# A change to a kernel

A Trainium2 kernel in raw Bass. Each change is traced through the code before it is run; then its result is given, and at the end why.

## The inputs

From the reference program:

~~~python
kernel_name = 'mk_perceiver_d1_seqx_r4_0b481d'
~~~

The reference program's inputs, by name, type and shape:

~~~text
x: float32 [4, 256, 256]
ctx_1024: float32 [4, 4096, 256]
mask_BxS2_bf1: bool [4, 4096]
L0_xattn_Wq: float32 [256, 1024]
L0_xattn_Wk: float32 [256, 1024]
L0_xattn_Wv: float32 [256, 1024]
L0_xattn_Wo: float32 [1024, 256]
L0_xattn_inv_temp: float32 [16]
L0_attn_rby: float32 [3]
L0_attn_Wq: float32 [256, 256]
L0_attn_bq: float32 [256]
L0_attn_Wk: float32 [256, 256]
L0_attn_bk: float32 [256]
L0_attn_Wv: float32 [256, 256]
L0_attn_bv: float32 [256]
L0_attn_Wo: float32 [256, 256]
L0_attn_bo: float32 [256]
L0_attn_ln_gamma: float32 [256]
L0_attn_ln_beta: float32 [256]
L0_ffn_w_gate: float32 [704, 256]
L0_ffn_w_up: float32 [704, 256]
L0_ffn_w_down: float32 [256, 704]
~~~

## The kernel

This version passes the check below. Parts that the changes do not touch are left out, as marked.

~~~python
import math
from contextlib import ExitStack
import numpy as np
import concourse.bass as bass
from concourse import mybir
F32 = mybir.dt.float32
F32R = mybir.dt.float32r
BF16 = mybir.dt.bfloat16
I32 = mybir.dt.int32
U8 = mybir.dt.uint8
U32 = mybir.dt.uint32
ALU = mybir.AluOpType
ACT = mybir.ActivationFunctionType
AX = mybir.AxisListType
RMAX = bass.bass_isa.ReduceOp.max
P = 128
B, T, DM = 4, 256, 256
S = 4096
H, D = 16, 64
TOPK = 32
NB = 2 * H // 2 // 2
PAIRS = B * NB
TT = T // P
CH = 1024
NC = S // CH
GRP = 128
NG = S // GRP
RUN = 512
RUNS = B * S // RUN
SLOW = 8 * NG
MASKED = -1.0e30
LOWEST = -3.0e38
EPS = 1e-5
WHOLE = (3,)
SPLIT = [c for c in range(NC) if c not in WHOLE]
PARTS = 1
assert 0 in SPLIT
def lows(tile, c):
    return len(SPLIT) * tile + SPLIT.index(c) + 1
def pair_schedule():
    behind = {(1, 0): ["V0"], (1, 2): ["V1"], (1, 3): ["V2"], (2, 0): ["V3"], (2, 1): ["K0"], (2, 2): ["QO"], (2, 3): ["K1"], (3, 0): ["K2"], (3, 2): ["OP"], (3, 3): ["K3"]}
    order = []
    for j in range(4):
        for c in range(NC):
            order += [("S", j, c), ("T", j, c)]
            for what in behind.get((j, c), []):
                order.append((what, 0, 0) if what in ("QO", "OP") else (what[0], int(what[1]), 0))
    return order
ORDER = pair_schedule()
USES = len(ORDER)
assert USES % 3 == 0
PROLOGUE = [("X", c, 0) for c in range(2)] + [("Q", 0, 0)] + [("K", n, 0) for n in range(NC)]
def uses_of(g):
    def there(use):
        kind, j, _ = use
        late = (kind == "T" and j < 2) or kind == "OP"
        if g == 0:
            return not late
        if g == PAIRS - 1:
            return kind != "K"
        if g == PAIRS:
            return late or kind == "QO"
        return True
# ... lines 64 to 68 left out
INDEX = {}
# ... lines 70 to 74 left out
PLACES = list(INDEX)
for _g in range(1, PAIRS - 1):
    assert all(INDEX[(_g, u)] == INDEX[(1, u)] + (_g - 1) * USES for u in ORDER)
def use_index(g, use):
    if isinstance(g, int):
        return INDEX[(g, use)]
    return g * USES + (INDEX[(1, use)] - USES)
def occupant(g, use):
    like = g if isinstance(g, int) else 2
    g0, before = PLACES[INDEX[(like, use)] - 3]
    return (g0 - like, before), g
def use_slot(g, use):
    return INDEX[(g if isinstance(g, int) else 1, use)] % 3
def build(nc, x, ctx_t, mask, w_pack, w_out, out, **later):
    with nc.sbuf_tensor("x_sb", [P, B * TT, DM], F32) as x_sb, nc.sbuf_tensor("ident", [P, P], F32) as ident:
        with ExitStack() as ctx:
            cross_attention(nc, ctx, x, ctx_t, mask, w_pack, w_out, x_sb, ident)
        with ExitStack() as ctx:
            self_attention_and_ffn(nc, ctx, x_sb, ident, out, **later)
def cross_attention(nc, ctx, x, ctx_t, mask, w_pack, w_out, x_sb, ident):
    def sb(name, shape, dt=F32):
        return ctx.enter_context(nc.sbuf_tensor(name, shape, dt))
    def psum(name, shape, dt=F32):
        return ctx.enter_context(nc.psum_tensor(name, shape, dt))
    def sem(name):
        return ctx.enter_context(nc.semaphore(name))
    WQ, WK, WT = 0, 4 * P, 6 * P
# ... lines 102 to 185 left out
    LOOPS = PAIRS // 2
    @block.sync
    def _(sp):
        def load_weights(p):
            sp.dma_start(weights[:], w_pack[p, :, 0:WT + 2]).then_inc(weights_in, 16)
        def load_weights_v(p):
            sp.dma_start(weights_v[:], w_pack[p, :, WT + 2:]).then_inc(weights_v_in, 16)
        def load_wo(g, parity, p):
            sp.dma_start(wo_sb[:, parity, :], w_out[p]).then_inc(wo_in[parity], 16)
        def load_ctx(b, n):
            sp.dma_start(ctx_sb[:, :, n * CH:(n + 1) * CH],
                         ctx_t[b, :, :, n * CH:(n + 1) * CH].rearrange("c p s -> p c s")).then_inc(ctx_in[n], 16)
        sp.dma_start(x_sb[:], x.rearrange("b (t p) c -> p (b t) c", p=P)).then_inc(x_in, 16)
        sp.dma_start(mask_u8, mask.rearrange("b (n k) -> (b n) k", k=RUN)).then_inc(mask_in, 16)
        load_weights(0)
        for n in range(NC):
            load_ctx(0, n)
        load_weights_v(0)
        load_wo(0, 0, 0)
        sp.wait_ge(ring_full, use_index(-1, ("K", NC - 1, 0)) + 1)
        load_weights(1)
        for k in range(PAIRS):
            if k % NB == NB - 1 and k + 1 < PAIRS:
                for n in range(NC):
                    sp.wait_ge(ring_full, use_index(k, ("V", n, 0)) + 1)
                    load_ctx((k + 1) // NB, n)
            if k + 1 < PAIRS:
                sp.wait_ge(ring_full, use_index(k, ("V", NC - 1, 0)) + 1)
                load_weights_v((k + 1) % NB)
            if k + 2 < PAIRS:
                sp.wait_ge(ring_full, use_index(k, ("K", NC - 1, 0)) + 1)
                load_weights((k + 2) % NB)
            if k + 1 < PAIRS:
                sp.wait_ge(ring_full, use_index(k, ORDER[-1]) + 1)
                load_wo(k + 1, (k + 1) % 2, (k + 1) % NB)
    @block.gpsimd
    def _(pool):
        pool.memset(ident[:], 0.0).then_inc(ident_step, 1)
        pool.memset(pick[:], 0.0).then_inc(ident_step, 1)
        pool.wait_ge(ident_step, 2)
# ... lines 226 to 235 left out
        def reduce_suspect(t):
            pool.wait_ge(suspect_sent, t + 1)
            pool.tensor_tensor(suspect_twice[:], suspect[:], suspect[:], ALU.add).then_inc(suspect_step, 1)
            pool.wait_ge(suspect_step, 1)
            pool.partition_all_reduce(suspect_all[:], suspect_twice[:], P, RMAX).then_inc(suspect_step, 1)
            pool.wait_ge(suspect_step, 2)
            pool.tensor_copy(suspect_int[:, 0:1], suspect_all[:]).then_inc(suspect_step, 1)
            pool.wait_ge(suspect_step, 3)
            pool.sem_clear(suspect_step)
            pool.sem_inc(suspect_ready, 1)
        def add_output(g, row):
            pool.wait_ge(ring_free, use_index(g + 1, ("OP", 0, 0)) + 1)
            pool.tensor_tensor(row, row, o_proj[:], ALU.add).then_inc(x_added, 1)
        def x_rows(g):
            if isinstance(g, int):
                b = g // NB
                return x_sb[:, b * TT:(b + 1) * TT, :]
            return x_sb[:, bass.ds((g // NB) * TT, TT), :]
        def addition(rows, c):
            pool.tensor_tensor(pool_waited[rows, c:c + 1], ident[rows, 0:1], ident[rows, 0:1], ALU.add)
        def split_keys(g, head, c, ready):
            rows = slice(head * D, (head + 1) * D)
# ... lines 258 to 268 left out
        def split_q(g, head, ready):
            pool.wait_ge(ring_free, ready + 1)
            addition(slice(0, P), NC)
            pool.tensor_scalar(q_high[:, head], q_both[:, head], 1.0, 1.0, ALU.mult, ALU.mult).then_inc(q_high_done, 1)
            pool.wait_ge(q_high_done, 2 * g + head + 1)
            pool.tensor_tensor(q_low[:, head], q_both[:, head], q_high[:, head].bitcast(F32), ALU.subtract)\
                .then_inc(q_split, 1)
            pool.wait_ge(q_split, 2 * g + head + 1)
# ... lines 277 to 324 left out
    def _(dve):
        steps = [0]
        def then(ins):
            steps[0] += 1
            ins.then_inc(ln_step, 1)
            dve.wait_ge(ln_step, steps[0])
        dve.memset(eps_col[:], EPS)
        dve.wait_ge(mask_in, 16)
        dve.tensor_scalar(counts, mask_u8, 0.5, None, ALU.is_lt, ALU.add, accum_out=missing[:])\
            .then_inc(missing_counted, 1)
        dve.wait_ge(ident_step, 3)
        dve.tensor_tensor(fold[:], ident[:, 0:D], ident[:, D:2 * D], ALU.add).then_inc(fold_ready, 1)
        dve.wait_ge(x_in, 16)
        for i in range(B * TT):
# ... lines 339 to 349 left out
        def group_tops(g, j, c):
            if c == 0 and not (isinstance(g, int) and g == 0 and j == 0):
                dve.wait_ge(suspect_sent, 4 * g + j)
            dve.wait_ge(ring_free, use_index(g, ("S", j, c)) + 1)
            dve.memset(waited[:, c:c + 1], 0.0)
            for k in range(c * (CH // GRP), (c + 1) * (CH // GRP)):
                last = dve.max(cand[:, 8 * k:8 * k + 8], scores[:, j % 2, k * GRP:(k + 1) * GRP])
            return last
# ... lines 358 to 360 left out
            def replaced(r):
                return dve.match_replace(cand_left[:], top[:, q, 8 * r - 8:8 * r], cand[:] if r == 1 else cand_left[:],
                                         LOWEST)
            def next_eight(r):
                return dve.max(top[:, q, 8 * r:8 * r + 8], cand_left[:])
# ... lines 366 to 398 left out
        def keep(t, q, c):
            dve.wait_ge(exp_done, 4 * t + c + 1)
            chunk = probs[:, q, c * CH:(c + 1) * CH]
            dve.scalar_tensor_tensor(out=chunk, in0=scores[:, q, c * CH:(c + 1) * CH],
                                     scalar=top[:, q, TOPK - 1:TOPK], in1=chunk, op0=ALU.is_ge, op1=ALU.mult,
                                     accum_out=part_sums[:, q, 1, c:c + 1]).then_inc(masked, 1)
        def sum_parts(t, q):
            dve.wait_ge(masked, 4 * t + NC)
            dve.tensor_reduce(row_sums[:, q, :], part_sums[:, q], AX.X, ALU.add).then_inc(sums_ready, 1)
        def divisor(t, q):
            dve.wait_ge(sums_ready, t + 1)
            dve.scalar_tensor_tensor(out=denom[:, q:q + 1], in0=row_sums[:, q, 0:1], scalar=1e-8,
                                     in1=row_sums[:, q, 1:2], op0=ALU.mult, op1=ALU.add).then_inc(denom_ready, 1)
        def inverse(t, q):
            dve.wait_ge(denom_ready, t + 1)
            dve.reciprocal(inv_denom[:, q:q + 1], denom[:, q:q + 1]).then_inc(norm_ready, 1)
        def low_turned(g, j, c):
            k = c % PARTS
            dve.wait_ge(ring_free, use_index(g, ("T", j, c)) + 1)
            dve.tensor_tensor(parts[:, k, 1, :], ring[use_slot(g, ("T", j, c))][:], parts[:, k, 0, :].bitcast(F32),
                              ALU.subtract).then_inc(turned_low, 1)
# ... lines 420 to 469 left out
    def _(act):
        act.wait_ge(ln_step, 2)
        act.activation(std, mean_var[:, :, 1:2], ACT.Sqrt, bias=eps_col[:]).then_inc(std_ready, 1)
        def copy(dst, src):
            return act.activation(dst, src, ACT.Copy)
        def take_q(slot):
            for head in range(2):
                ins = act.activation(q_both[:, head, :], ring[slot][:, head * T:(head + 1) * T], ACT.Copy,
                                     scale=weights[:, WT + head:WT + head + 1])
            return ins
        def take_kv(n, slot):
            return copy(keys[:, n * CH:(n + 1) * CH], ring[slot][:])
        for use in PROLOGUE:
# ... lines 483 to 492 left out
        def exponentials(t, q, c):
            if c == 0:
                act.wait_ge(max_ready, t + 1)
            act.activation(probs[:, q, c * CH:(c + 1) * CH], scores[:, q, c * CH:(c + 1) * CH], ACT.Exp,
                           bias=neg_max[:, q:q + 1], scale=float(D) ** -0.5,
                           accum_out=part_sums[:, q, 0, c:c + 1]).then_inc(exp_done, 1)
        def take_raw(t, j):
            act.wait_ge(pv_done, 4 * t + 4)
            copy(o_raw[:], o_acc[:, j % 2, :]).then_inc(raw_taken, 1)
        def take_output(t, j):
            head, half = j // 2, j % 2
            act.wait_ge(folded, t + 1)
            act.wait_ge(norm_ready, t + 1)
            act.activation(o_pair[:, half, head * D:(head + 1) * D], o_folded[:, j % 2, 0:D], ACT.Copy,
                           scale=inv_denom[:, j % 2:j % 2 + 1]).then_inc(o_read, 1)
        def pair(g, parity):
            first, last, left = (isinstance(g, int) and g == k for k in (0, PAIRS - 1, PAIRS))
            for use in (uses_of(g) if isinstance(g, int) else ORDER):
# ... lines 511 to 521 left out
                elif kind == "T":
                    if c in SPLIT and not (first and j == 2 and c < PARTS):
                        act.wait_ge(pv_done, 4 * (t - 2) + (c - PARTS + 1 if c >= PARTS else SPLIT[c - PARTS] - 3))
                    copy(parts[:, c % PARTS, 0, :] if c in SPLIT else probs[:, j % 2, c * CH:(c + 1) * CH],
                         ring[slot][:]).then_inc(ring_free, 1)
                elif kind in "KV":
                    if kind == "V":
                        act.wait_ge(keys_low, 8 if first else 8 * g + 4 + j + 1)
                    elif kind == "K":
                        act.wait_ge(v_low, 4 * g + j + 1)
# ... lines 532 to 559 left out
    def _(pe):
        def begin(g, use):
            index = use_index(g, use)
            if not (isinstance(index, int) and index < 3):
                pe.wait_ge(ring_free, index - 2)
                (g0, (kind, j, c)), at = occupant(g, use)
                if kind == "T" and c in SPLIT:
                    pe.wait_ge(turned_low, lows(4 * (at + g0) + j - 2, c))
        def turn_x(c, slot):
            for i in range(B * TT):
                last = pe.transpose(ring[slot][:, i * P:(i + 1) * P], xn[:, i, c * P:(c + 1) * P], ident[:])
            return last
        def project_q(g, slot):
            if isinstance(g, int):
                at = g // NB * T
            else:
                at = (g // NB) * T
            for head in range(2):
                for c in range(2):
                    w = WQ + (2 * c + head) * P
                    last = pe.matmul(ring[slot][:, head * T:(head + 1) * T],
                                     weights[:, w:w + P],
                                     xnT[:, c, bass.ds(at, T)], start=(c == 0), stop=(c == 1))
            return last
        def project_k(n, slot):
            for u in range(CH // 512):
                for c in range(2):
                    at = n * CH + u * 512
                    w = WK + c * P
                    last = pe.matmul(ring[slot][:, u * 512:(u + 1) * 512], weights[:, w:w + P],
                                     ctx_sb[:, c, at:at + 512], start=(c == 0), stop=(c == 1))
            return last
        def project_v(n, slot):
            for i in range(CH // P):
                for c in range(2):
                    at = n * CH + i * P
                    w = c * P
                    last = pe.matmul(ring[slot][:, i * P:(i + 1) * P], ctx_sb[:, c, at:at + P],
                                     weights_v[:, w:w + P], start=(c == 0), stop=(c == 1))
            return last
        def need_context(g, n):
            pe.wait_ge(ctx_in[n], (g // NB) * 16 + 16)
        pe.wait_ge(ident_step, 3)
        pe.wait_ge(xn_ready, 1)
        for use in PROLOGUE:
# ... lines 605 to 639 left out
        def add_parts(tile, j):
            pe.wait_ge(raw_taken, tile + 1)
            if not (isinstance(tile, int) and tile < 2):
                pe.wait_ge(o_read, tile - 1)
            for i in range(2):
                last = pe.matmul(o_folded[:, j % 2, 0:D], o_raw[:, i * P:(i + 1) * P], fold[:], start=(i == 0), stop=(i == 1))
            last.then_inc(folded, 1)
        def pair(g, i, parity, with_mask):
            first, last, left = (isinstance(g, int) and g == k for k in (0, PAIRS - 1, PAIRS))
            def last_chunk(j):
                multiply_values(4 * g + j - 3, (j - 3) % 4, NC - 1, g if j == 3 else g - 1,
                                use_index(g, ("T", j - 1, NC - 1)) if j else use_index(g - 1, ("T", 3, NC - 1)))
            for use in (uses_of(g) if isinstance(g, int) else ORDER):
# ... lines 653 to 663 left out
                if kind == "S":
                    head, half = j // 2, j % 2
                    b = g // NB
                    if half == 0:
                        pe.wait_ge(keys_low, 8 * g + (2 * c + head if first else 4 * head + c) + 1)
                    if half == 0 and c == 0:
                        pe.wait_ge(q_split, 2 * g + head + 1)
# ... lines 671 to 723 left out
        def all_pairs(with_mask):
            pair(0, 0, 0, with_mask)
            pair(1, 0, 1, with_mask)
            with pe.Fori(1, PAIRS // 2 - 1) as i:
                pair(2 * i, i, 0, with_mask)
                pair(2 * i + 1, i, 1, with_mask)
            pair(PAIRS - 2, PAIRS // 2 - 1, 0, with_mask)
            pair(PAIRS - 1, PAIRS // 2 - 1, 1, with_mask)
            pair(PAIRS, PAIRS // 2, 0, with_mask)
# ... lines 733 to 738 left out
I = 704
IT = -(-I // P)
FH, FD = 16, 16
FPAD = 32
QC = FH * FPAD // P
HG = 4
UNITS = TT * (FH // HG)
BLK = 16
PHASE = 0.1 * math.sin(2.0 * math.pi * 0.25)
OUT_EPS = 0.1 * math.sin(2.0 * math.pi * 0.5)
ROUND_HALF = 1.5 * 2.0 ** 22
ROUND_ONE = 1.5 * 2.0 ** 23
ROUND_TWO = 1.5 * 2.0 ** 24
TWO_PI_A = 6.28125
TWO_PI_B = float(np.float32(2.0 * math.pi - 6.28125))
TWO_PI_C = 2.0 * math.pi - 6.28125 - TWO_PI_B
PI_BELOW = 3.1415925
def head_of(u, h):
    return h * (FH // HG) + u % (FH // HG)
def self_attention_and_ffn(nc, ctx, x_sb, ident, out, sa_wq, sa_wk, sa_wv, sa_wo, sa_cols, sa_rows, rby, freqs, positions,
                           w_gate, w_up, w_down):
    def sb(name, shape, dt=F32):
        return ctx.enter_context(nc.sbuf_tensor(name, shape, dt))
    def psum(name, shape, dt=F32):
        return ctx.enter_context(nc.psum_tensor(name, shape, dt))
    def sem(name):
        return ctx.enter_context(nc.semaphore(name))
# ... lines 766 to 783 left out
    encoding = sb("encoding", [P, TT, DM])
    gate_in = sb("gate_in", [P, IT * DM])
    up_in = sb("up_in", [P, IT * DM])
    down_in = sb("down_in", [P, TT * I])
    gateT = sb("gateT", [P, 2, IT * P])
    upT = sb("upT", [P, 2, IT * P])
    downT = sb("downT", [P, IT, DM])
    WIDE = IT * DM
    qa = sb("qa", [P, WIDE])
    qb = sb("qb", [P, WIDE])
    qn = sb("qn", [P, WIDE])
    scale = sb("scale", [P, WIDE // BLK])
    inv_scale = sb("inv_scale", [P, WIDE // BLK])
    stats2 = sb("stats2", [P, TT, 6])
    mv2 = sb("mv2", [P, TT, 2])
# ... lines 799 to 808 left out
    inv_sums = sb("inv_sums", [P, TT, FH])
    eT_sb = sb("eT_sb", [P, 2, HG * TT * P])
    o_sb = sb("o_sb", [P, TT, DM])
    y_sb = sb("y_sb", [P, TT, DM])
    xf = sb("xf", [P, TT, DM])
    xfq = sb("xfq", [P, TT, DM])
    silu_sb = sb("silu_sb", [P, I])
    h_sb = sb("h_sb", [P, I])
    hq_sb = sb("hq_sb", [P, I])
    hT_sb = sb("hT_sb", [P, IT * P])
    x_out = sb("x_out", [P, TT, DM])
    logits = [psum(f"logits{i}", [P, HG * T]) for i in range(2)]
    eT_ps = psum("eT_ps", [P, HG * TT * P])
    o_ps = psum("o_ps", [P, 512])
    turn_ps = psum("turn_ps", [P, 512])
    consts_in = sem("consts_in")
    ffn_in = sem("ffn_in")
    prep_step = sem("prep_step")
    reduced_ready = sem("reduced_ready")
    encoding_ready = sem("encoding_ready")
    w_quant = sem("w_quant")
    w_turned = sem("w_turned")
    w_taken = sem("w_taken")
    dve_step = sem("dve_step")
    var_ready = sem("var_ready")
# ... lines 834 to 837 left out
    q_full, k_full, v_full = sem("q_full"), sem("k_full"), sem("v_full")
    q_taken, k_taken, v_taken = sem("q_taken"), sem("k_taken"), sem("v_taken")
    logits_full, top_ready, exp_ready = sem("logits_full"), sem("top_ready"), sem("exp_ready")
    eT_full, eT_taken, av_done = sem("eT_full"), sem("eT_taken"), sem("av_done")
    proj_full = sem("proj_full")
    gate_full, up_full, silu_ready = sem("gate_full"), sem("up_full"), sem("silu_ready")
    hq_ready, hT_full, hT_taken = sem("hq_ready"), sem("hT_full"), sem("hT_taken")
    down_full, row_done, out_done = sem("down_full"), sem("row_done"), [sem(f"out_done{i}") for i in range(TT)]
    block = ctx.enter_context(nc.Block())
    HALVES = [(0, 512), (512, I - 512)]
    def weight_turned(dst, n):
        if dst == 2:
            return downT[:, 2 * n:2 * n + 2, :].rearrange("p a c -> p (a c)")
        return (gateT, upT)[dst][:, n, :]
    WEIGHT_TURNS = [(0, 0), (0, 1), (1, 0), (1, 1), (2, 0), (2, 1), (2, 2)]
    @block.sync
    def _(sp):
        for dst, src in ((wq_sb, sa_wq), (wk_sb, sa_wk), (wv_sb, sa_wv), (wo2_sb, sa_wo), (cols, sa_cols),
                         (rows, sa_rows), (rby_sb, rby), (freqs_sb, freqs), (pos_sb, positions)):
            sp.dma_start(dst[:], src).then_inc(consts_in, 16)
        for dst, src in ((gate_in, w_gate), (up_in, w_up), (down_in, w_down)):
            sp.dma_start(dst[:], src).then_inc(ffn_in, 16)
        out_rows = out.rearrange("b (t p) c -> b p t c", p=P)
        with sp.Fori(0, B) as b:
            for half in range(TT):
                sp.wait_ge(row_done, b * TT + half + 1)
                sp.dma_start(out_rows[b, :, half, :], x_out[:, half, :]).then_inc(out_done[half], 16)
        for half in range(TT):
            sp.wait_ge(out_done[half], 16 * B)
    @block.vector
    def _(dve):
        class Chain:
            def __init__(self, sem):
                self.sem, self.n = sem, 0
            def __call__(self, ins):
                self.n += 1
                ins.then_inc(self.sem, 1)
                dve.wait_ge(self.sem, self.n)
            def restart(self):
                self.n += 1
                dve.memset(small[:], 0.0).then_inc(self.sem, 1)
                dve.wait_ge(self.sem, self.n)
                dve.sem_clear(self.sem)
        def quantise(link, dst, src, n):
            k = n // BLK
            blocks = src.rearrange("p (k e) -> p k e", e=BLK)
            def blocked(t):
                return t[:, 0:n].rearrange("p (k e) -> p k e", e=BLK)
            def spread(t):
                return t[:, 0:k].unsqueeze(2).broadcast_to((P, k, BLK))
            link(dve.tensor_reduce(scale[:, 0:k], blocks, AX.X, ALU.max, apply_absolute_value=True))
            link(dve.tensor_scalar(scale[:, 0:k], scale[:, 0:k], 1.0 / 6.0, 1e-12, ALU.mult, ALU.max))
            link(dve.reciprocal(inv_scale[:, 0:k], scale[:, 0:k]))
            link(dve.tensor_scalar(inv_scale[:, 0:k], inv_scale[:, 0:k], 1.0 - 2.0 ** -24, None, ALU.mult))
            link(dve.tensor_tensor(blocked(qn), blocks, spread(inv_scale), ALU.mult))
            link(dve.tensor_scalar(qn[:, 0:n].bitcast(U32), qn[:, 0:n].bitcast(U32), 0x7FFFFFFF, None,
                                   ALU.bitwise_and))
            link(dve.tensor_scalar(qa[:, 0:n], qn[:, 0:n], 2.0, ROUND_HALF, ALU.min, ALU.add))
            link(dve.tensor_scalar(qb[:, 0:n], qn[:, 0:n], 4.0, 2.0, ALU.min, ALU.max))
            link(dve.tensor_scalar(qb[:, 0:n], qb[:, 0:n], ROUND_ONE, ROUND_ONE + 2.0, ALU.add, ALU.subtract))
            link(dve.scalar_tensor_tensor(out=qa[:, 0:n], in0=qa[:, 0:n], scalar=ROUND_HALF, in1=qb[:, 0:n],
                                          op0=ALU.subtract, op1=ALU.add))
            link(dve.tensor_scalar(qn[:, 0:n], qn[:, 0:n], 4.0, ROUND_TWO, ALU.max, ALU.add))
            link(dve.scalar_tensor_tensor(out=qa[:, 0:n], in0=qn[:, 0:n], scalar=ROUND_TWO + 4.0, in1=qa[:, 0:n],
                                          op0=ALU.subtract, op1=ALU.add))
            link(dve.tensor_tensor(blocked(qa), blocked(qa), spread(scale), ALU.mult))
            return dve.scalar_tensor_tensor(out=dst.bitcast(U32), in0=src.bitcast(U32), scalar=0x80000000,
                                            in1=qa[:, 0:n].bitcast(U32), op0=ALU.bitwise_and, op1=ALU.bitwise_or)
        link = Chain(prep_step)
# ... lines 907 to 909 left out
        MUL, ADD = ALU.mult, ALU.add
        def weighted(dst, base, *terms):
            link(dve.memset(dst, base))
            for col, w in terms:
                link(dve.scalar_tensor_tensor(out=dst, in0=col, scalar=w, in1=dst, op0=MUL, op1=ADD))
        weighted(logit_scale[:], 1.0, (red, 0.1), (blue, 0.05), (yellow, 0.15))
        link(dve.tensor_scalar(logit_scale[:], logit_scale[:], FD ** -0.5, None, MUL))
        weighted(out_scale[:], 1.0, (yellow, OUT_EPS))
        weighted(gamma_scale[:], 1.0, (red, 0.1), (yellow, 0.05))
        weighted(eps2[:], 1.0, (blue, 0.1))
        link(dve.tensor_scalar(eps2[:], eps2[:], EPS, None, MUL))
        link(dve.tensor_scalar(rows[:, 2, :], rows[:, 2, :], gamma_scale[:], None, MUL))
        weighted(small[:], 1.0, (yellow, PHASE))
        link(dve.tensor_scalar(freqs_sb[:], freqs_sb[:], small[:], None, MUL))
        link(dve.reciprocal(freqs_sb[:], freqs_sb[:]))
        for half in range(TT):
            link(dve.tensor_scalar(angle[:, half, :], freqs_sb[:], pos_sb[:, half:half + 1], None, MUL))
        for c in range(2):
            link(dve.tensor_scalar(turns[:], angle[:], 0.5 / math.pi, 0.25 * c, MUL, ADD))
            link(dve.tensor_scalar(turns[:], turns[:], ROUND_ONE, ROUND_ONE, ADD, ALU.subtract))
            link(dve.scalar_tensor_tensor(out=reduced[:, c], in0=turns[:], scalar=-TWO_PI_A, in1=angle[:], op0=MUL, op1=ADD))
            for part in (TWO_PI_B, TWO_PI_C):
                link(dve.scalar_tensor_tensor(out=reduced[:, c], in0=turns[:], scalar=-part, in1=reduced[:, c],
                                              op0=MUL, op1=ADD))
            if c:
                link(dve.tensor_scalar(reduced[:, c], reduced[:, c], 0.5 * math.pi, None, ADD))
            link(dve.tensor_scalar(reduced[:, c], reduced[:, c], PI_BELOW, -PI_BELOW, ALU.min, ALU.max))
        dve.sem_inc(reduced_ready, 1)
        dve.wait_ge(ffn_in, 16 * 3)
        for t, n in ((gate_in, IT * DM), (up_in, IT * DM), (down_in, TT * I)):
            link(quantise(link, t[:, 0:n], t[:, 0:n], n))
            dve.sem_inc(w_quant, 1)
        dve.wait_ge(encoding_ready, 1)
        def normalise(link, dst, src, k, eps_ready=None):
            for half in range(TT):
                ins = dve.bn_stats(stats2[:, half, :], src[:, half, :])
            link(ins)
            for half in range(TT):
                ins = dve.bn_aggr(mv2[:, half, :], stats2[:, half, :])
            ins.then_inc(var_ready, 1)
            dve.wait_ge(std_done, k + 1)
            link(dve.reciprocal(rstd2[:], std2[:]))
            for half in range(TT):
                ins = dve.tensor_scalar(dst[:, half, :], src[:, half, :], mv2[:, half, 0:1], rstd2[:, half:half + 1],
                                        ALU.subtract, MUL)
            return ins
        def batch(b):
            link = Chain(dve_step)
            x_rows = x_sb[:, bass.ds(b * TT, TT), :]
            link(normalise(link, xq, x_rows, 3 * b))
            dve.tensor_tensor(xq[:], xq[:], encoding[:], ADD).then_inc(rows_ready, 1)
            dve.wait_ge(q_full, b + 1)
            for c in range(QC):
                ins = dve.tensor_scalar(q_sb[:, c, :], logits[0][:, c * T:(c + 1) * T], cols[:, 0, c:c + 1],
                                        logit_scale[:], ADD, MUL)
            ins.then_inc(q_taken, 1)
            dve.wait_ge(v_full, b + 1)
            dve.tensor_tensor(v2_sb[:], o_ps[:].rearrange("p (t c) -> p t c", c=DM),
                              rows[:, 0, :].unsqueeze(1).broadcast_to((P, TT, DM)), ADD).then_inc(v_taken, 1)
            def take_turned(u):
                dve.wait_ge(eT_full, b * UNITS + u + 1)
                if u >= 2:
                    dve.wait_ge(av_done, b * UNITS + u - 1)
                dve.tensor_copy(eT_sb[:, u % 2, :], eT_ps[:]).then_inc(eT_taken, 1)
            for u in range(UNITS):
                dve.wait_ge(logits_full, b * UNITS + u + 1)
                if u >= 2:
                    dve.wait_ge(exp_ready, b * UNITS + u - 1)
                dve.tensor_reduce(neg_top[:, u % 2, :], logits[u % 2][:].rearrange("p (h k) -> p h k", k=T), AX.X,
                                  ALU.max, negate=True).then_inc(top_ready, 1)
                if u >= 1:
                    take_turned(u - 1)
            take_turned(UNITS - 1)
            dve.wait_ge(exp_ready, (b + 1) * UNITS)
            link(dve.reciprocal(inv_sums[:], sums[:]))
            link(dve.tensor_scalar(inv_sums[:], inv_sums[:], out_scale[:], None, MUL))
            dve.wait_ge(av_done, (b + 1) * UNITS)
            dve.tensor_tensor(o_sb[:].rearrange("p t (h d) -> p (t h) d", d=FD), o_ps[:].rearrange("p (k d) -> p k d", d=FD),
                              inv_sums[:].rearrange("p t h -> p (t h)").unsqueeze(2).broadcast_to((P, TT * FH, FD)),
                              MUL).then_inc(rows_ready, 1)
            link(dve.tensor_tensor(xq[:], xq[:], rows[:, 1, :].unsqueeze(1).broadcast_to((P, TT, DM)), ADD))
            dve.wait_ge(proj_full, b + 1)
            link(dve.tensor_tensor(y_sb[:], eT_ps[:, 0:512].rearrange("p (t c) -> p t c", c=DM), xq[:], ADD))
            link(normalise(link, y_sb, y_sb, 3 * b + 1))
            link(dve.tensor_tensor(y_sb[:], y_sb[:], rows[:, 2, :].unsqueeze(1).broadcast_to((P, TT, DM)), MUL))
            link(dve.tensor_tensor(y_sb[:], y_sb[:], rows[:, 3, :].unsqueeze(1).broadcast_to((P, TT, DM)), ADD))
            link(dve.tensor_tensor(y_sb[:], y_sb[:], x_rows, ADD))
            link(normalise(link, xf, y_sb, 3 * b + 2))
            flat = "p t c -> p (t c)"
            quantise(link, xfq[:].rearrange(flat), xf[:].rearrange(flat), TT * DM).then_inc(rows_ready, 1)
            for half in range(TT):
                n = b * TT + half + 1
                dve.wait_ge(silu_ready, n)
                dve.wait_ge(up_full, n)
                link(dve.tensor_tensor(h_sb[:], silu_sb[:], logits[1][:, 0:I], MUL))
                quantise(link, hq_sb[:], h_sb[:], I).then_inc(hq_ready, 1)
                dve.wait_ge(down_full, n)
                if not isinstance(b, int):
                    dve.wait_ge(out_done[half], 16 * b)
                dve.tensor_tensor(x_out[:, half, :], o_ps[:, 0:DM], y_sb[:, half, :], ADD).then_inc(row_done, 1)
            link.restart()
        batch(0)
        with dve.Fori(1, B) as b:
            batch(b)
    @block.scalar
    def _(act):
        act.wait_ge(reduced_ready, 1)
        act.activation(encoding[:, :, 0:DM:2], reduced[:, 0], ACT.Sin)
        act.activation(encoding[:, :, 1:DM:2], reduced[:, 1], ACT.Sin).then_inc(encoding_ready, 1)
        for k, (dst, n) in enumerate(WEIGHT_TURNS):
            act.wait_ge(w_turned, k + 1)
            act.activation(weight_turned(dst, n), logits[k % 2][:, 0:IT * P] if dst < 2 else
                           logits[k % 2][:, 0:512], ACT.Copy).then_inc(w_taken, 1)
        def std(k, eps):
            act.wait_ge(var_ready, k + 1)
            act.activation(std2[:], mv2[:, :, 1], ACT.Sqrt, bias=eps[:]).then_inc(std_done, 1)
        def take_turned(k):
            act.wait_ge(turned_full, k + 1)
            act.activation(turned[:].rearrange("p c t -> p (c t)"), turn_ps[:], ACT.Copy).then_inc(turned_taken, 1)
        with act.Fori(0, B) as b:
            std(3 * b, eps1)
            take_turned(3 * b)
            act.wait_ge(k_full, b + 1)
            for c in range(QC):
                ins = act.activation(k_sb[:, c, :], logits[1][:, c * T:(c + 1) * T], ACT.Identity, bias=cols[:, 1, c:c + 1])
            ins.then_inc(k_taken, 1)
            for u in range(UNITS):
                act.wait_ge(top_ready, b * UNITS + u + 1)
                if u >= 2:
                    act.wait_ge(eT_full, b * UNITS + u - 1)
                for h in range(HG):
                    half, head = u // (FH // HG), head_of(u, h)
                    ins = act.activation(e_sb[:, u % 2, h, :], logits[u % 2][:, h * T:(h + 1) * T], ACT.Exp,
                                         bias=neg_top[:, u % 2, h:h + 1], accum_out=sums[:, half, head:head + 1])
                ins.then_inc(exp_ready, 1)
            take_turned(3 * b + 1)
            std(3 * b + 1, eps2)
            std(3 * b + 2, eps1)
            take_turned(3 * b + 2)
            for half in range(TT):
                n = b * TT + half + 1
                act.wait_ge(gate_full, n)
                act.activation(silu_sb[:], logits[0][:, 0:I], ACT.Silu).then_inc(silu_ready, 1)
                act.wait_ge(hT_full, n)
                act.activation(hT_sb[:, 0:5 * P], eT_ps[:, 0:5 * P], ACT.Copy)
                act.activation(hT_sb[0:I - 5 * P, 5 * P:6 * P], eT_ps[0:I - 5 * P, 5 * P:6 * P], ACT.Copy).then_inc(hT_taken, 1)
    @block.tensor
    def _(pe):
        for k, (dst, n) in enumerate(WEIGHT_TURNS):
            pe.wait_ge(w_quant, dst + 1)
            if k >= 2:
                pe.wait_ge(w_taken, k - 1)
            o = logits[k % 2]
            if dst < 2:
                src = (gate_in, up_in)[dst]
                for i in range(IT):
                    ins = pe.transpose(o[:, i * P:(i + 1) * P], src[:, i * DM + n * P:i * DM + (n + 1) * P], ident[:])
            else:
                for i in range(2):
                    kk = 2 * n + i
                    w = min(P, I - kk * P)
                    for r in range(TT):
                        ins = pe.transpose(o[0:w, i * DM + r * P:i * DM + (r + 1) * P],
                                           down_in[:, r * I + kk * P:r * I + kk * P + w], ident[:])
            ins.then_inc(w_turned, 1)
        pe.wait_ge(w_taken, len(WEIGHT_TURNS))
        def turn(k, src):
            pe.wait_ge(rows_ready, k + 1)
            for c in range(2):
                for half in range(TT):
                    at = c * T + half * P
                    ins = pe.transpose(turn_ps[:, at:at + P], src[:, half, c * P:(c + 1) * P], ident[:])
            ins.then_inc(turned_full, 1)
            pe.wait_ge(turned_taken, k + 1)
        def halves(half):
            return slice(half * P, (half + 1) * P)
        with pe.Fori(0, B) as b:
            turn(3 * b, xq)
            for w, o, full in ((wq_sb, logits[0], q_full), (wk_sb, logits[1], k_full)):
                for m in range(QC):
                    for c in range(2):
                        ins = pe.matmul(o[:, m * T:(m + 1) * T], w[:, c, m * P:(m + 1) * P], turned[:, c, :],
                                        start=(c == 0), stop=(c == 1))
                ins.then_inc(full, 1)
            for half in range(TT):
                for c in range(2):
                    ins = pe.matmul(o_ps[:, half * DM:(half + 1) * DM], turned[:, c, halves(half)], wv_sb[:, c, :],
                                    start=(c == 0), stop=(c == 1))
            ins.then_inc(v_full, 1)
            pe.wait_ge(q_taken, b + 1)
            pe.wait_ge(k_taken, b + 1)
            def values(u):
                pe.wait_ge(eT_taken, b * UNITS + u + 1)
                half = u // (FH // HG)
                for h in range(HG):
                    head = head_of(u, h)
                    for s in range(TT):
                        at = (h * TT + s) * P
                        ins = pe.matmul(o_ps[:, half * DM + head * FD:half * DM + (head + 1) * FD],
                                        eT_sb[:, u % 2, at:at + P], v2_sb[:, s, head * FD:(head + 1) * FD],
                                        start=(s == 0), stop=(s == TT - 1))
                ins.then_inc(av_done, 1)
            def turn_probs(u):
                pe.wait_ge(exp_ready, b * UNITS + u + 1)
                if u >= 1:
                    pe.wait_ge(eT_taken, b * UNITS + u)
                for h in range(HG):
                    for s in range(TT):
                        at = (h * TT + s) * P
                        ins = pe.transpose(eT_ps[:, at:at + P], e_sb[:, u % 2, h, s * P:(s + 1) * P], ident[:])
                ins.then_inc(eT_full, 1)
            for u in range(UNITS):
# ... lines 1122 to 1124 left out
                for h in range(HG):
                    head = head_of(u, h)
                    r = head * FPAD % P
                    ins = pe.matmul(logits[u % 2][:, h * T:(h + 1) * T], q_sb[r:r + FPAD, head * FPAD // P, halves(half)],
                                    k_sb[r:r + FPAD, head * FPAD // P, :], start=True, stop=True)
                ins.then_inc(logits_full, 1)
# ... lines 1131 to 1139 left out
            turn(3 * b + 1, o_sb)
            for half in range(TT):
                for c in range(2):
                    ins = pe.matmul(eT_ps[:, half * DM:(half + 1) * DM], turned[:, c, halves(half)], wo2_sb[:, c, :],
                                    start=(c == 0), stop=(c == 1))
            ins.then_inc(proj_full, 1)
            turn(3 * b + 2, xfq)
            for half in range(TT):
                n = b * TT + half + 1
                for w, o, full in ((gateT, logits[0], gate_full), (upT, logits[1], up_full)):
                    for at, width in HALVES:
                        for c in range(2):
                            ins = pe.matmul(o[:, at:at + width], turned[:, c, halves(half)], w[:, c, at:at + width],
                                            start=(c == 0), stop=(c == 1))
                    ins.then_inc(full, 1)
                pe.wait_ge(hq_ready, n)
                for i in range(IT):
                    w = min(P, I - i * P)
                    ins = pe.transpose(eT_ps[0:w, i * P:(i + 1) * P], hq_sb[:, i * P:i * P + w], ident[:])
                ins.then_inc(hT_full, 1)
                pe.wait_ge(hT_taken, n)
                for i in range(IT):
                    w = min(P, I - i * P)
                    ins = pe.matmul(o_ps[:, 0:DM], hT_sb[0:w, i * P:(i + 1) * P], downT[0:w, i, :],
                                    start=(i == 0), stop=(i == IT - 1))
                ins.then_inc(down_full, 1)
                pe.wait_ge(row_done, n)
def kernel(**inputs):
    import concourse.bacc as _bacc
    from concourse.bass_utils import run_bass_kernel_spmd as _run
    a = {k: np.asarray(v) for k, v in inputs.items()}
    half = P // 2
    def pair_columns(w):
        return w.reshape(2, P, NB, P).transpose(2, 1, 0, 3).reshape(NB, P, 2 * P)
    def rows_of(w):
        return w.reshape(-1, P, w.shape[1]).transpose(1, 0, 2)
    def padded_heads(w):
        w = w.reshape(FH, FD, -1)
        return np.concatenate([w, np.zeros((FH, FPAD - FD, w.shape[2]), w.dtype)], axis=1).reshape(FH * FPAD, -1)
    def across(v):
        return np.broadcast_to(v[None, ...], (P,) + v.shape)
    def padded_rows(w):
        return np.concatenate([w, np.zeros((IT * P - I, w.shape[1]), w.dtype)], axis=0)
    freqs = np.power(np.float32(10000.0), (2.0 * np.arange(0, DM, 2, dtype=np.float32) / DM).astype(np.float32))
    def twice(w):
        w = w.reshape(2, P, NB, 2, 1, half).transpose(2, 1, 0, 3, 4, 5)
        return np.broadcast_to(w, w.shape[:4] + (2, half)).reshape(NB, P, 4 * P)
    temps = np.broadcast_to(a["L0_xattn_inv_temp"].reshape(NB, 1, 2), (NB, P, 2))
    arrays = {
        "x": a["x"],
        "ctx_t": a["ctx_1024"].transpose(0, 2, 1).reshape(B, 2, P, S),
        "mask": a["mask_BxS2_bf1"].view(np.uint8),
        "w_pack": np.concatenate([twice(a["L0_xattn_Wq"]), pair_columns(a["L0_xattn_Wk"]), temps,
                                  pair_columns(a["L0_xattn_Wv"])], axis=2),
        "w_out": a["L0_xattn_Wo"].reshape(NB, P, DM),
        "sa_wq": rows_of(padded_heads(a["L0_attn_Wq"]).T),
        "sa_wk": rows_of(padded_heads(a["L0_attn_Wk"]).T),
        "sa_wv": rows_of(a["L0_attn_Wv"].T),
        "sa_wo": rows_of(a["L0_attn_Wo"].T),
        "sa_cols": np.stack([padded_heads(a[f"L0_attn_b{n}"][:, None]).reshape(QC, P).T for n in "qk"], axis=1),
        "sa_rows": across(np.stack([a["L0_attn_bv"], a["L0_attn_bo"], a["L0_attn_ln_gamma"], a["L0_attn_ln_beta"]])),
        "rby": across(a["L0_attn_rby"]),
        "freqs": across(freqs.astype(np.float32)),
        "positions": np.arange(T, dtype=np.float32).reshape(TT, P).T,
        "w_gate": rows_of(padded_rows(a["L0_ffn_w_gate"])).reshape(P, IT * DM),
        "w_up": rows_of(padded_rows(a["L0_ffn_w_up"])).reshape(P, IT * DM),
        "w_down": rows_of(a["L0_ffn_w_down"]).reshape(P, TT * I),
    }
    nc = _bacc.Bacc("TRN2", target_bir_lowering=False, num_devices=1, dynamic_dma_scratch_size=1024)
    aps = {}
    arrays = {k: np.ascontiguousarray(v) for k, v in arrays.items()}
    for name, v in arrays.items():
        aps[name] = nc.dram_tensor(name, v.shape, mybir.dt.from_np(v.dtype), kind="ExternalInput").ap()
    out = nc.dram_tensor("out", (B, T, DM), F32, kind="ExternalOutput").ap()
    build(nc, out=out, **aps)
    r = _run(nc, [arrays], core_ids=[0])
    return r.results[0]["out"]
~~~

## The check

Each version is built for the chip and then run in the instruction-level simulator with its race detector on. The run must end, and the outputs must be finite and agree with the reference within bounds. A version can fail by a data race, a semaphore race, a deadlock, NaN or inf, wrong values, a read of memory that it has not written, or a refusal by the build. The simulator fills memory that was never written with NaN and refuses most reads of bytes that still belong to an earlier tile. The race detector takes semaphore waits and drains, with what follows from them, as order. Queue order serves between TensorE's matmuls and transposes, except in the row-tile case below; on another engine it does not order a compute instruction's write after an earlier compute instruction's read, whatever the distance. It also counts as data races, when nothing orders them, two engines on one PSUM bank and 32-partition quadrant, reads included; two matmuls from different row tiles of one tiling mode into one bank and quadrant; and two Pool instructions in which different Q7 cores both read or both write the same 16 partitions, the cores being counted from each operand's start partition. A wait on an engine's compute instruction covers its earlier compute instructions. Most reads of SBUF or PSUM bytes last written under another tensor's name are refused, padding included.

## Change 1, to the kernel above

~~~diff
--- before.py
+++ after.py
@@ -812,15 +812,16 @@
     y_sb = sb("y_sb", [P, TT, DM])
     xf = sb("xf", [P, TT, DM])
     xfq = sb("xfq", [P, TT, DM])
-    silu_sb = sb("silu_sb", [P, I])
+    silu_sb = sb("silu_sb", [P, TT, I])
     h_sb = sb("h_sb", [P, I])
-    hq_sb = sb("hq_sb", [P, I])
-    hT_sb = sb("hT_sb", [P, IT * P])
+    hq_sb = sb("hq_sb", [P, TT, I])
+    hT_sb = sb("hT_sb", [P, TT, IT * P])
     x_out = sb("x_out", [P, TT, DM])
     logits = [psum(f"logits{i}", [P, HG * T]) for i in range(2)]
     eT_ps = psum("eT_ps", [P, HG * TT * P])
     o_ps = psum("o_ps", [P, 512])
     turn_ps = psum("turn_ps", [P, 512])
+    down_ps = (o_ps, turn_ps)
     consts_in = sem("consts_in")
     ffn_in = sem("ffn_in")
     prep_step = sem("prep_step")
@@ -841,6 +842,7 @@
     eT_full, eT_taken, av_done = sem("eT_full"), sem("eT_taken"), sem("av_done")
     proj_full = sem("proj_full")
     gate_full, up_full, silu_ready = sem("gate_full"), sem("up_full"), sem("silu_ready")
+    h_done = sem("h_done")
     hq_ready, hT_full, hT_taken = sem("hq_ready"), sem("hT_full"), sem("hT_taken")
     down_full, row_done, out_done = sem("down_full"), sem("row_done"), [sem(f"out_done{i}") for i in range(TT)]
     block = ctx.enter_context(nc.Block())
@@ -935,11 +937,14 @@
                 link(dve.tensor_scalar(reduced[:, c], reduced[:, c], 0.5 * math.pi, None, ADD))
             link(dve.tensor_scalar(reduced[:, c], reduced[:, c], PI_BELOW, -PI_BELOW, ALU.min, ALU.max))
         dve.sem_inc(reduced_ready, 1)
-        dve.wait_ge(ffn_in, 16 * 3)
-        for t, n in ((gate_in, IT * DM), (up_in, IT * DM), (down_in, TT * I)):
-            link(quantise(link, t[:, 0:n], t[:, 0:n], n))
-            dve.sem_inc(w_quant, 1)
-        dve.wait_ge(encoding_ready, 1)
+        def quantise_weights(link, k):
+            t = (gate_in, up_in, down_in)[k // 3]
+            blocks = (TT * I if k // 3 == 2 else IT * DM) // BLK
+            start, end = (blocks * i // 3 * BLK for i in (k % 3, k % 3 + 1))
+            dve.wait_ge(ffn_in, 16 * 3)
+            link(quantise(link, t[:, start:end], t[:, start:end], end - start))
+            if k % 3 == 2:
+                dve.sem_inc(w_quant, 1)
         def normalise(link, dst, src, k, eps_ready=None):
             for half in range(TT):
                 ins = dve.bn_stats(stats2[:, half, :], src[:, half, :])
@@ -955,9 +960,14 @@
             return ins
         def batch(b):
             link = Chain(dve_step)
+            first = isinstance(b, int)
             x_rows = x_sb[:, bass.ds(b * TT, TT), :]
             link(normalise(link, xq, x_rows, 3 * b))
+            if first:
+                dve.wait_ge(encoding_ready, 1)
             dve.tensor_tensor(xq[:], xq[:], encoding[:], ADD).then_inc(rows_ready, 1)
+            if first:
+                quantise_weights(link, 0)
             dve.wait_ge(q_full, b + 1)
             for c in range(QC):
                 ins = dve.tensor_scalar(q_sb[:, c, :], logits[0][:, c * T:(c + 1) * T], cols[:, 0, c:c + 1],
@@ -979,6 +989,8 @@
                                   ALU.max, negate=True).then_inc(top_ready, 1)
                 if u >= 1:
                     take_turned(u - 1)
+                if first:
+                    quantise_weights(link, u + 1)
             take_turned(UNITS - 1)
             dve.wait_ge(exp_ready, (b + 1) * UNITS)
             link(dve.reciprocal(inv_sums[:], sums[:]))
@@ -1001,12 +1013,16 @@
                 n = b * TT + half + 1
                 dve.wait_ge(silu_ready, n)
                 dve.wait_ge(up_full, n)
-                link(dve.tensor_tensor(h_sb[:], silu_sb[:], logits[1][:, 0:I], MUL))
-                quantise(link, hq_sb[:], h_sb[:], I).then_inc(hq_ready, 1)
-                dve.wait_ge(down_full, n)
-                if not isinstance(b, int):
+                dve.tensor_tensor(h_sb[:], silu_sb[:, half, :], logits[1][:, 0:I], MUL).then_inc(h_done, 1)
+                dve.wait_ge(h_done, n)
+                link(quantise(link, hq_sb[:, half, :], h_sb[:], I))
+                dve.sem_inc(hq_ready, 1)
+            for half in range(TT):
+                dve.wait_ge(down_full, b * TT + half + 1)
+                if not first:
                     dve.wait_ge(out_done[half], 16 * b)
-                dve.tensor_tensor(x_out[:, half, :], o_ps[:, 0:DM], y_sb[:, half, :], ADD).then_inc(row_done, 1)
+                dve.tensor_tensor(x_out[:, half, :], down_ps[half][:, 0:DM], y_sb[:, half, :], ADD)\
+                    .then_inc(row_done, 1)
             link.restart()
         batch(0)
         with dve.Fori(1, B) as b:
@@ -1016,17 +1032,20 @@
         act.wait_ge(reduced_ready, 1)
         act.activation(encoding[:, :, 0:DM:2], reduced[:, 0], ACT.Sin)
         act.activation(encoding[:, :, 1:DM:2], reduced[:, 1], ACT.Sin).then_inc(encoding_ready, 1)
-        for k, (dst, n) in enumerate(WEIGHT_TURNS):
-            act.wait_ge(w_turned, k + 1)
-            act.activation(weight_turned(dst, n), logits[k % 2][:, 0:IT * P] if dst < 2 else
-                           logits[k % 2][:, 0:512], ACT.Copy).then_inc(w_taken, 1)
+        def take_weights(*steps):
+            for k in steps:
+                dst, n = WEIGHT_TURNS[k]
+                act.wait_ge(w_turned, k + 1)
+                act.activation(weight_turned(dst, n), logits[k % 2][:, 0:IT * P] if dst < 2 else
+                               logits[k % 2][:, 0:512], ACT.Copy).then_inc(w_taken, 1)
         def std(k, eps):
             act.wait_ge(var_ready, k + 1)
             act.activation(std2[:], mv2[:, :, 1], ACT.Sqrt, bias=eps[:]).then_inc(std_done, 1)
         def take_turned(k):
             act.wait_ge(turned_full, k + 1)
             act.activation(turned[:].rearrange("p c t -> p (c t)"), turn_ps[:], ACT.Copy).then_inc(turned_taken, 1)
-        with act.Fori(0, B) as b:
+        def batch(b):
+            first = isinstance(b, int)
             std(3 * b, eps1)
             take_turned(3 * b)
             act.wait_ge(k_full, b + 1)
@@ -1043,36 +1062,48 @@
                                          bias=neg_top[:, u % 2, h:h + 1], accum_out=sums[:, half, head:head + 1])
                 ins.then_inc(exp_ready, 1)
             take_turned(3 * b + 1)
+            if first:
+                take_weights(0)
             std(3 * b + 1, eps2)
+            if first:
+                take_weights(1, 2, 3)
             std(3 * b + 2, eps1)
+            if first:
+                take_weights(4, 5, 6)
             take_turned(3 * b + 2)
             for half in range(TT):
                 n = b * TT + half + 1
                 act.wait_ge(gate_full, n)
-                act.activation(silu_sb[:], logits[0][:, 0:I], ACT.Silu).then_inc(silu_ready, 1)
-                act.wait_ge(hT_full, n)
-                act.activation(hT_sb[:, 0:5 * P], eT_ps[:, 0:5 * P], ACT.Copy)
-                act.activation(hT_sb[0:I - 5 * P, 5 * P:6 * P], eT_ps[0:I - 5 * P, 5 * P:6 * P], ACT.Copy).then_inc(hT_taken, 1)
+                act.activation(silu_sb[:, half, :], logits[0][:, 0:I], ACT.Silu).then_inc(silu_ready, 1)
+            for half in range(TT):
+                act.wait_ge(hT_full, b * TT + half + 1)
+                act.activation(hT_sb[:, half, 0:5 * P], eT_ps[:, 0:5 * P], ACT.Copy)
+                act.activation(hT_sb[0:I - 5 * P, half, 5 * P:6 * P], eT_ps[0:I - 5 * P, 5 * P:6 * P],
+                               ACT.Copy).then_inc(hT_taken, 1)
+        batch(0)
+        with act.Fori(1, B) as b:
+            batch(b)
     @block.tensor
     def _(pe):
-        for k, (dst, n) in enumerate(WEIGHT_TURNS):
-            pe.wait_ge(w_quant, dst + 1)
-            if k >= 2:
-                pe.wait_ge(w_taken, k - 1)
-            o = logits[k % 2]
-            if dst < 2:
-                src = (gate_in, up_in)[dst]
-                for i in range(IT):
-                    ins = pe.transpose(o[:, i * P:(i + 1) * P], src[:, i * DM + n * P:i * DM + (n + 1) * P], ident[:])
-            else:
-                for i in range(2):
-                    kk = 2 * n + i
-                    w = min(P, I - kk * P)
-                    for r in range(TT):
-                        ins = pe.transpose(o[0:w, i * DM + r * P:i * DM + (r + 1) * P],
-                                           down_in[:, r * I + kk * P:r * I + kk * P + w], ident[:])
-            ins.then_inc(w_turned, 1)
-        pe.wait_ge(w_taken, len(WEIGHT_TURNS))
+        def turn_weights():
+            for k, (dst, n) in enumerate(WEIGHT_TURNS):
+                pe.wait_ge(w_quant, dst + 1)
+                if k >= 2:
+                    pe.wait_ge(w_taken, k - 1)
+                o = logits[k % 2]
+                if dst < 2:
+                    src = (gate_in, up_in)[dst]
+                    for i in range(IT):
+                        ins = pe.transpose(o[:, i * P:(i + 1) * P], src[:, i * DM + n * P:i * DM + (n + 1) * P], ident[:])
+                else:
+                    for i in range(2):
+                        kk = 2 * n + i
+                        w = min(P, I - kk * P)
+                        for r in range(TT):
+                            ins = pe.transpose(o[0:w, i * DM + r * P:i * DM + (r + 1) * P],
+                                               down_in[:, r * I + kk * P:r * I + kk * P + w], ident[:])
+                ins.then_inc(w_turned, 1)
+            pe.wait_ge(w_taken, len(WEIGHT_TURNS))
         def turn(k, src):
             pe.wait_ge(rows_ready, k + 1)
             for c in range(2):
@@ -1083,7 +1114,7 @@
             pe.wait_ge(turned_taken, k + 1)
         def halves(half):
             return slice(half * P, (half + 1) * P)
-        with pe.Fori(0, B) as b:
+        def attention(b):
             turn(3 * b, xq)
             for w, o, full in ((wq_sb, logits[0], q_full), (wk_sb, logits[1], k_full)):
                 for m in range(QC):
@@ -1143,27 +1174,38 @@
                     ins = pe.matmul(eT_ps[:, half * DM:(half + 1) * DM], turned[:, c, halves(half)], wo2_sb[:, c, :],
                                     start=(c == 0), stop=(c == 1))
             ins.then_inc(proj_full, 1)
+        def feed_forward(b):
             turn(3 * b + 2, xfq)
             for half in range(TT):
                 n = b * TT + half + 1
+                if half:
+                    pe.wait_ge(h_done, n - 1)
                 for w, o, full in ((gateT, logits[0], gate_full), (upT, logits[1], up_full)):
                     for at, width in HALVES:
                         for c in range(2):
                             ins = pe.matmul(o[:, at:at + width], turned[:, c, halves(half)], w[:, c, at:at + width],
                                             start=(c == 0), stop=(c == 1))
                     ins.then_inc(full, 1)
+            for half in range(TT):
+                n = b * TT + half + 1
                 pe.wait_ge(hq_ready, n)
                 for i in range(IT):
                     w = min(P, I - i * P)
-                    ins = pe.transpose(eT_ps[0:w, i * P:(i + 1) * P], hq_sb[:, i * P:i * P + w], ident[:])
+                    ins = pe.transpose(eT_ps[0:w, i * P:(i + 1) * P], hq_sb[:, half, i * P:i * P + w], ident[:])
                 ins.then_inc(hT_full, 1)
                 pe.wait_ge(hT_taken, n)
                 for i in range(IT):
                     w = min(P, I - i * P)
-                    ins = pe.matmul(o_ps[:, 0:DM], hT_sb[0:w, i * P:(i + 1) * P], downT[0:w, i, :],
-                                    start=(i == 0), stop=(i == IT - 1))
+                    ins = pe.matmul(down_ps[half][:, 0:DM], hT_sb[0:w, half, i * P:(i + 1) * P],
+                                    downT[0:w, i, :], start=(i == 0), stop=(i == IT - 1))
                 ins.then_inc(down_full, 1)
-                pe.wait_ge(row_done, n)
+            pe.wait_ge(row_done, (b + 1) * TT)
+        attention(0)
+        turn_weights()
+        feed_forward(0)
+        with pe.Fori(1, B) as b:
+            attention(b)
+            feed_forward(b)
 def kernel(**inputs):
     import concourse.bacc as _bacc
     from concourse.bass_utils import run_bass_kernel_spmd as _run
~~~

### Trace

1. The hunks, in order.
- SBUF: `silu_sb`, `hq_sb` become [P, 2, 704], `hT_sb` [P, 2, 768]; `down_ps = (o_ps, turn_ps)`.
- New semaphore `h_done`.
- DVE: weight quantising becomes `quantise_weights(link, k)`, nine pieces on chain `dve_step`; the `encoding_ready` wait leaves the prologue.
- DVE `batch`: `encoding_ready` wait and piece 0 in batch 0.
- DVE unit loop: pieces 1 to 8.
- DVE FFN: `h_done`, `hq_ready` by `sem_inc`, output adds in a second loop from `down_ps[half]`.
- ACT: `take_weights`, `batch(b)`.
- ACT: takes 0, 1-3, 4-6 around the `std` calls; Silu loop split from the hT copies.
- PE: `turn_weights()`; `attention(b)`.
- PE: `feed_forward(b)`, `h_done` wait, one `row_done` wait; order attention(0), turn_weights, feed_forward(0), loop.

2. Pieces. IT = 6, UNITS = 2 × 4 = 8, so k runs 0..8. Gate and up: 96 blocks, cuts 0, 512, 1024, 1536. Down: 88 blocks; `blocks * i // 3 * BLK` gives 0, 464, 928, 1408. All cuts are multiples of 16, so the values are unchanged. `w_quant` rises at k = 2, 5, 8, each after a `link` wait, reaching 3 as `dst + 1` needs. Scratch `qa`, `qn`, `scale` is reused only after the previous piece's final `link`.

3. Removed waits. In the old code PE's first attention matmul came after `w_quant`, hence after every DVE prologue wait. Is `wq_sb` loaded now? `turn(0, xq)` waits `rows_ready >= 1`, raised by DVE in batch 0, after its prologue. The prologue reads `rows` and `freqs_sb`; lines 907 to 909, where a `consts_in` wait would stand, are left out. Any wait there precedes `rows_ready`. ACT's `eps1`, `eps2` and `cols` reads follow `var_ready` or `k_full`, both behind that prologue. `encoding` is read after the moved `encoding_ready` wait.

4. Does `turn_weights` overwrite live logits? Lines 1122 to 1124 and 1131 to 1139 are left out. The printed chain suffices: `turn(1, o_sb)` waits `rows_ready >= 2`, raised by DVE after `dve.wait_ge(exp_ready, 8)`, and it covers DVE's earlier `tensor_reduce` reads. So the ACT and DVE reads of both logits tiles precede the transposes. Step k ≥ 2 waits `w_taken >= k - 1`, freeing `logits[k % 2]`. DVE touches only `eT_ps` and SBUF meanwhile.

5. Deadlock in batch 0? ACT: take_turned(1), take 0, std(1), takes 1-3, std(2), takes 4-6, take_turned(2). Take 0 needs `w_turned >= 1`: PE issues it after `proj_full`, `w_quant` being 3 already. std(1) needs `var_ready >= 2`, from DVE after `proj_full`, independent of takes. Turns 2, 3 need `w_taken` 1, 2: met by takes 0, 1. Turn 4 needs 3, turn 5 needs 4. std(2) needs `var_ready >= 3`, needing only `std_done >= 2`. Turn 6 needs take 4, after std(2). PE then waits `w_taken >= 7` and runs `turn(2, xfq)`. No cycle.

6. Unwritten PSUM in take 6? dst = 2, n = 2: kk = 5 has w = 704 − 640 = 64, so partitions 64..127 of `logits[0][:, 256:512]` are not written by that turn, yet the copy reads all 128. Who wrote them? Turn 4 (kk = 0, 1, w = 128) wrote `logits[0][:, 0:512]` in full under the same name. The read is of written bytes, and the down matmul uses `downT[0:w, i, :]` only.

7. Gate and up, half 1. PE rewrites `logits[0]` and `logits[1]` after `h_done >= n - 1`: b = 0 needs 1, b = 1 needs 3, b = 3 needs 7. The DVE multiply for half 0 reads `logits[1]` and follows `silu_ready >= n`, so ACT's read of `logits[0]` is covered too. Silu half 1 waits `gate_full >= n`; it reads `logits[0]` while DVE may read `logits[1]`, separate two-bank tensors. Half 0 of the FFN follows `w_taken >= 7` in batch 0, and `rows_ready` later.

8. `h_sb` reuse. Half 1's multiply writes `h_sb`, which half 0's final quantise instruction reads as `src`. The new `link(quantise(...))` waits on that instruction, so the write is ordered. The read after write has `dve.wait_ge(h_done, n)`. `hq_ready` is a sequencer increment, and the Trainium skill, "PSUM — Partial Sum Buffer", warns that such an increment is no completion signal; here it is issued behind the `link` wait. `silu_sb[:, half]` in the next batch is written after `gate_full`, behind PE's `row_done` wait, which covers DVE's earlier reads.

9. `eT_ps` and `hT_sb`. Half 0: PE waits `hq_ready >= 1`, transposes, ACT copies, PE waits `hT_taken >= 1`. Half 1's transposes come after that wait, so ACT's reads of `eT_ps` are done. DVE's `y_sb` read of `eT_ps` precedes `rows_ready >= 3`. `hT_sb[:, half]` is rewritten a batch later after `hT_full`, raised by a later PE instruction than the matmuls reading it. The partial copy writes partitions 0..63 of columns 640..767, exactly what i = 5 reads.

10. `down_ps`. Half 0 writes `o_ps[:, 0:256]`, last read by DVE before `rows_ready >= 3b + 2`. Half 1 writes `turn_ps[:, 0:256]`, last read by ACT in take_turned(3b+2), which PE awaited through `turned_taken >= 3b + 3`. It opens with `start=(i == 0)`, resetting the written bits. DVE reads `o_ps` while PE writes `turn_ps`: one bank each, no collision. PSUM stays 2 + 2 + 2 + 1 + 1 = 8 banks. The next `turn` writes `turn_ps` after `row_done >= (b + 1) * 2`: 2, 4, 6. Each add has one PSUM input. Row tiles: the K = 64 matmul at i = 5 starts at partition 0; the K = 128 matmuls use another tiling mode, outside the stated conflict.

11. FFN cycle? DVE half 1 needs `silu_ready`, `up_full` = 2, which need `h_done >= 1` only. ACT finishes both Silus before `hT_full`; PE reaches `hq_ready >= 1` after the half 1 matmuls. DVE waits `down_full` after both `hq_ready` increments. `out_done[half] >= 16 * b` still guards `x_out`. Counts per batch stay two each.

12. `dve_step`. Batch 0 has a longer count, with its own `Chain`, ending in `restart()`; every increment is waited at once, so the clear follows all of them. `link` evaluates `quantise` first, keeping counts in order. ACT and PE peel batch 0 with unchanged index formulas.

13. Space. Growth is 2816 + 2816 + 3072 = 8704 bytes per partition. Printed buffers of this phase plus `x_sb` come to roughly 90 KiB; lines 766 to 783 and 799 to 808 are left out, so no total is formed.

14. No fault follows from the printed lines. The riskiest new access is the half 1 down matmul into `turn_ps`, closed by `pe.wait_ge(turned_taken, k + 1)` before and `pe.wait_ge(row_done, (b + 1) * TT)` after. Next is the logits reuse, closed by `pe.wait_ge(h_done, n - 1)`. The version should pass.

Verdict before the run: it passes the check (chance of passing: 85 in 100).

### Result

The version passed the check.

## Why change 1 passed

A near version failed with a data race:

~~~text
PsumBankConflict: PSUM bank conflict (core 0): PE WRITE(o_ps) and the earlier DVE READ(o_ps) both use PSUM bank 6, partitions 0-31, and nothing orders them: the earlier instruction is DVE instruction #7324 and engine PE is only synchronized with DVE instructions through #7323.
Prior Instruction I-14488 : DVE TensorTensor wait:S[down_full]>=1 out=[dt.float32@x_out_set:[[512, 128], [1, 256]]] in=[dt.float32@o_ps_set:[[512, 128], [1, 256]], dt.float32@y_sb_set:[[512, 128], [1, 256]]] op=AluOpType.add  update:S[row_done]++1
[cut]
~~~

From that version to this one:

~~~diff
--- before.py
+++ after.py
@@ -822,4 +822,5 @@
     o_ps = psum("o_ps", [P, 512])
     turn_ps = psum("turn_ps", [P, 512])
+    down_ps = (o_ps, turn_ps)
     consts_in = sem("consts_in")
     ffn_in = sem("ffn_in")
@@ -1021,5 +1022,5 @@
                 if not first:
                     dve.wait_ge(out_done[half], 16 * b)
-                dve.tensor_tensor(x_out[:, half, :], o_ps[:, half * DM:(half + 1) * DM], y_sb[:, half, :], ADD)\
+                dve.tensor_tensor(x_out[:, half, :], down_ps[half][:, 0:DM], y_sb[:, half, :], ADD)\
                     .then_inc(row_done, 1)
             link.restart()
@@ -1196,5 +1197,5 @@
                 for i in range(IT):
                     w = min(P, I - i * P)
-                    ins = pe.matmul(o_ps[:, half * DM:(half + 1) * DM], hT_sb[0:w, half, i * P:(i + 1) * P],
+                    ins = pe.matmul(down_ps[half][:, 0:DM], hT_sb[0:w, half, i * P:(i + 1) * P],
                                     downT[0:w, i, :], start=(i == 0), stop=(i == IT - 1))
                 ins.then_inc(down_full, 1)
~~~

The riskiest place is the down projection. The change moves `pe.wait_ge(row_done, ...)` out of the half loop, so PE starts half 1's down matmuls after `hq_ready` and `hT_taken` only. Neither covers DVE's add for half 0, which runs after `down_full` and reads `o_ps`.

`o_ps = psum("o_ps", [P, 512])` is 512 fp32, one 2 KiB bank. The near version put both halves there through `o_ps[:, half * DM:(half + 1) * DM]`: disjoint columns, same bank. Its message names the reader, the add into `x_out` waiting on `down_full >= 1` (I-14488), and a PE write to `o_ps` in bank 6; the writer's line is cut off, but in that version the only PE writes to `o_ps` between `down_full >= 1` and the `row_done` wait are half 1's down matmuls.

The rule comes from the message and from the Trainium skill, "PSUM — Partial Sum Buffer": two engines on one bank and quadrant collide even at different addresses. On a chip this was not run.

`down_ps = (o_ps, turn_ps)` sends half 1 to another bank. `turn_ps` is free by then, because `turn` ends with `pe.wait_ge(turned_taken, k + 1)`. The next `turn` writes it only after `pe.wait_ge(row_done, (b + 1) * TT)`. In the original kernel `pe.wait_ge(row_done, n)` inside the loop protected the shared `o_ps[:, 0:DM]`.

The trace in hindsight. Step 10 decided it: it placed DVE's read of `o_ps` and PE's write of `turn_ps` in separate banks and named both guards of `turn_ps`. The near version's conflict confirms that this was the live risk.

Three steps hold a false detail, none of which changes the verdict. Step 13 puts the printed buffers plus `x_sb` at roughly 90 KiB; after the change they add up to 104,640 bytes, about 102 KiB per partition. Step 7 says that DVE may read `logits[1]` during half 1's Silu; it cannot, because half 0's multiply ends before `h_done` lets PE raise `gate_full` again and half 1's multiply waits on `silu_ready`. What can overlap that Silu is PE's write of `logits[1]`, which lies in other banks. Step 3 says that `w_quant` followed every DVE prologue wait in the old code; the `encoding_ready` wait stood after the last `w_quant` increment and reached PE through `rows_ready`.

Step 3 rested on the left-out lines for the `consts_in` wait, step 4 noted left-out PE lines, and step 13 formed no space total. The pass settles these for the simulator: no race on the constants or the logits tiles, and the buffers fit.

To carry over. When a change moves a PE wait on the PSUM reader out of a loop so that the next matmul group overlaps the previous evacuation, check that the two outputs lie in different banks; disjoint columns of one 512-fp32 tile are not enough. For a borrowed PSUM tile, find the wait on its last reader and the wait before its next writer.
